# A change to a kernel

A Trainium2 kernel in raw Bass. Each change is traced through the code before it is run; then its result is given, and at the end why.

## The inputs

From the reference program:

~~~python
kernel_name = 'mk_adaln_d1_jaxref_r8_0e0a1a'
~~~

The reference program's inputs, by name, type and shape:

~~~text
L0_attn_hidden_states: float32 [32, 256, 128]
L0_attn_w_q: float32 [32, 128]
L0_attn_w_k: float32 [32, 128]
L0_attn_w_v: float32 [32, 128]
L0_attn_w_o: float32 [128, 32]
L0_attn_gate: float32 [1]
L0_attn_memory: float32 [32, 32]
L0_attn_memory_norm: float32 [32]
L0_ffn_w_gate: float32 [8, 128]
L0_ffn_W1: float32 [8, 128, 512]
L0_ffn_b1: float32 [8, 512]
L0_ffn_W2: float32 [8, 512, 128]
L0_ffn_b2: float32 [8, 128]
L0_c: float32 [32, 128]
L0_wmod: float32 [128, 768]
~~~

## The kernel

This version passes the check below. Parts that the changes do not touch are left out, as marked.

~~~python
import concourse.bass as bass
from concourse import mybir
from contextlib import ExitStack
import numpy as np
def build_adaln_block(nc, A):
    f32, f16 = mybir.dt.float32, mybir.dt.float16
    i32, u32 = mybir.dt.int32, mybir.dt.uint32
    ALU, ACT, AX = mybir.AluOpType, mybir.ActivationFunctionType, mybir.AxisListType
    ds = bass.ds
    BATCH, SEQ, D = 32, 256, 128
    DM = 32
    E, FF = 8, 512
    TOK = 128
    TILES = BATCH * SEQ // TOK
    PAIRS = BATCH // 2
    PT = 4
    W = D + 1
    LN_EPS, CLIP = 1e-5, 1e-6
    GROUPS = 3
    GPAIRS = (9, 5, 2)
    G0 = tuple(sum(GPAIRS[:g]) * PT for g in range(GROUPS))
    GT = tuple(n * PT for n in GPAIRS)
    GTM = max(GT)
    SLOT, SH = 2 * TOK, 2
    RING = 4
    ROUNDS = tuple(-(-(2 * TOK * n // SLOT + E - 1) // RING) for n in GT)
    ST = tuple(n * RING for n in ROUNDS)
    S0 = tuple(sum(ST[:g]) for g in range(GROUPS))
    SLOTS = sum(ST)
    BODY = 2 * RING
    TURNS = SLOTS // BODY
    JT = 2 * TOK * GTM // 2 // SLOT
    CH = 4
    CHUNKS = TILES // CH
    YRING = 8
    LN1 = (0, 2 * PT, TILES)
    MIX0, MIXES = ST[0] // BODY + 2, 2
    KB = FF // 128
    ctx = ExitStack()
    with ctx:
        def sb(name, shape, dt):
            return ctx.enter_context(nc.sbuf_tensor(name, shape, dt))
        def pb(name, shape, dt):
            return ctx.enter_context(nc.psum_tensor(name, shape, dt))
        def sem(name):
            return ctx.enter_context(nc.semaphore(name))
        X = sb("X", [128, TILES * D], f32)
        GA = sb("GA", [128, BATCH * D], f32)
        ROW = sb("ROW", [128, TILES * 2 * D], f16)
        ident = sb("ident", [128, 128], f32)
        mask = sb("mask", [128, 3 * TOK], f32)
        ones = sb("ones", [128, 128], f32)
        cT = sb("cT", [128, BATCH], f32)
        ce = sb("ce", [128, BATCH], f32)
        cs = sb("cs", [128, BATCH], f32)
        wmod = sb("wmod", [128, 6 * D], f32)
        modT = sb("modT", [128, 6 * BATCH], f32)
        gr = sb("gr", [BATCH, 4 * D], f32)
        wqk = sb("wqk", [128, 2 * DM], f32)
        wv = sb("wv", [DM, D], f32)
        woT = sb("woT", [DM, D], f32)
        memT = sb("memT", [DM, 4 * DM], f32)
        mn2 = sb("mn2", [4 * DM, 1], f32)
        gate = sb("gate", [128, 1], f32)
# ... lines 65 to 75 left out
        ATT = sb("ATT", [128, 8 * PT * D], f32)
        def attention(n, m=1):
            return ATT[:, n * PT * D:(n + m) * PT * D]
        XN, HT = (attention(n, 2).rearrange("p (b c) -> p b c", b=2) for n in (0, 2))
        EX = sb("EX", [128, SEQ], f32)
        RL = sb("RL", [128, SEQ], f32)
        SIG = sb("SIG", [128, 2, SEQ], f32)
        VP = sb("VP", [128, 2, PT, W], f32)
        AM = sb("AM", [128, 2, 3 * TOK], f32)
        DN = sb("DN", [128, 8], f32)
        RC = sb("RC", [128, 8], f32)
# ... lines 87 to 91 left out
        HH = sb("HH", [128, PT * TOK], f16)
        HL = sb("HL", [128, PT * TOK], f16)
        KT = sb("KT", [128, 2, SEQ], f32)
        identh = sb("identh", [128, 128], f16)
        wgh = sb("wgh", [128, 2 * E], f16)
        LGT = sb("LGT", [128, TILES * E], f32)
        RT = sb("RT", [128, 12, GTM * E], f32)
        RS = sb("RS", [128, 12, GTM], f32)
        RC16 = sb("RC16", [128, GTM * E], f16)
        CW = sb("CW", [128, 2, TILES], f32)
        POS = sb("POS", [128, 2 * TILES], u32)
        EXPT = sb("EXPT", [128, SLOTS], i32)
        KE = sb("KE", [128, 6, E], f32)
        CMP = sb("CMP", [128, max(ST) * E], f32)
        iotaf = sb("iotaf", [128, 512], f32)
        iota_e = sb("iota_e", [128, GTM * E], f32)
        iota_j = sb("iota_j", [128, E * JT], f32)
        iota_s = sb("iota_s", [128, max(ST) * E], f32)
        notfirst = sb("notfirst", [128, E * TILES], f32)
        upper = sb("upper", [128, 128], f16)
        onesh = sb("onesh", [128, 128], f16)
        WST = sb("WST", [128, 2, E * FF], f32)
        W1S, W2S = (WST[:, n, :].bitcast(f16) for n in range(2))
        WT = sb("WT", [128, 2 * FF], f32)
        YG = ROW[:].bitcast(f32)
# ... lines 117 to 121 left out
        zero = sb("zero", [128, 2 * D], f16)
        flag = sb("flag", [1, CHUNKS], f32)
        XR = sb("XR", [128, RING, SH * 2 * D], f16)
        XT = WT[:].bitcast(f16).rearrange("p (r c) -> p r c", r=4)
        G = attention(0, 4).rearrange("p (r c) -> p r c", r=2)
        GH, GL = (attention(n, 2).bitcast(f16).rearrange("p (r c) -> p r c", r=2) for n in (4, 6))
        YR = VP[:].rearrange("p a b c -> p (a b c)")[:, 0:RING * SH * D].rearrange("p (r c) -> p r c", r=RING)
# ... lines 129 to 137 left out
        xg = [nc.dram_tensor(f"slot_rows{g}", [ST[g] * SLOT, 2 * D], f16).ap() for g in range(GROUPS)]
        yg = [nc.dram_tensor(f"slot_out{g}", [ST[g] * SLOT, D], f32).ap() for g in range(GROUPS)]
        gsc = nc.dram_tensor("gate_rows", [BATCH, 2 * D], f32).ap()
# ... lines 141 to 143 left out
        const_ready, vset = sem("const_ready"), sem("vset")
        ones_ready = sem("ones_ready")
        c_exp, ln1_ln, ln1_exp, g_exp = sem("c_exp"), sem("ln1_ln"), sem("ln1_exp"), sem("g_exp")
        silu_ready, prep_mm, mod_ready = sem("silu_ready"), sem("prep_mm"), sem("mod_ready")
        ln1_var, ln1_ready, gr_ready, bnd_ready, bnd_all = (sem("ln1_var"), sem("ln1_ready"), sem("gr_ready"),
                                                           sem("bnd_ready"), sem("bnd_all"))
        w_ready = sem("w_ready")
        xn_ready, t1_done, hT_ready = sem("xn_ready"), sem("t1_done"), sem("hT_ready")
        qk_done, v_done, er_ready, vp_ready = sem("qk_done"), sem("v_done"), sem("er_ready"), sem("vp_ready")
        sig_ready, sc_done, am_ready, av_done = sem("sig_ready"), sem("sc_done"), sem("am_ready"), sem("av_done")
        rc_link, rc_ready, t1_ready, t2_ready = sem("rc_link"), sem("rc_ready"), sem("t1_ready"), sem("t2_ready")
        x1_link, var_ready, rs0_link, rs0_ready = sem("x1_link"), sem("var_ready"), sem("rs0_link"), sem("rs0_ready")
        rs_link, xn2_ready, t2x_done, h2t_ready = sem("rs_link"), sem("xn2_ready"), sem("t2x_done"), sem("h2t_ready")
        x_kept, rl_link, lg_done, lgt_ready, kt_ready = (sem("x_kept"), sem("rl_link"), sem("lg_done"), sem("lgt_ready"),
                                                         sem("kt_ready"))
        tb_done, hi_ready, lo_ready, row_ready, newton_link, qk_free = (sem("tb_done"), sem("hi_ready"), sem("lo_ready"), sem("row_ready"), sem("newton_link"), sem("qk_free"))
        w_in, zero_ready, zeroed, iota_done, rconst = (sem("w_in"), sem("zero_ready"), sem("zeroed"), sem("iota_done"),
                                                       sem("rconst"))
        wb_ready, wb_all, sw_ready, ws_step, ws_ready = (sem("wb_ready"), sem("wb_all"), sem("sw_ready"),
                                                         sem("ws_step"), sem("ws_ready"))
        r_link, z_ready, ez_ready, c_ready, rank_done, pos_ready, rbase_link = (
            sem("r_link"), sem("z_ready"), sem("ez_ready"), sem("c_ready"), sem("rank_done"), sem("pos_ready"),
            sem("rbase_link"))
        scattered = [sem(f"scattered{g}") for g in range(GROUPS)]
        xr_in = [sem(f"xr_in{k}") for k in range(RING)]
        y_out = [sem(f"y_out{k}") for k in range(RING)]
        gathered = [sem(f"gathered{n}") for n in range(2)]
        rows_in = sem("rows_in")
        gb_in, attention_over = sem("gb_in"), sem("attention_over")
        tr_done, xt_ready, up_done, g_ready, gh_ready, gl_ready, down_done, y_ready = (
            sem("tr_done"), sem("xt_ready"), sem("up_done"), sem("g_ready"), sem("gh_ready"), sem("gl_ready"),
            sem("down_done"), sem("y_ready"))
        mix_link, mixed = sem("mix_link"), sem("mixed")
        block = ctx.enter_context(nc.Block())
        def ge(eng, s, v):
            if isinstance(v, int) and v <= 0:
                return
            eng.wait_ge(s, v)
        def links(eng, s, base):
            n = [0]
            def link(ins):
                n[0] += 1
                ins.then_inc(s, 1)
                eng.wait_ge(s, base + n[0])
            return link
        def steps(eng, step, route, after={}):
            for p in range(-1, 3):
                step(p, p % 2)
                after.get(p, lambda: None)()
            for first, last in ((0, 4), (4, 6)):
                with eng.Fori(first, last) as n:
                    for k in range(2):
                        step(2 * n + 3 + k, 1 - k)
                if first == 0:
                    route(0)
            for p in range(PAIRS - 1, PAIRS + 2):
                step(p, p % 2)
                if p == sum(GPAIRS[:2]) + 1:
                    route(1)
            route(2)
        def ffn_loop(eng, stages, mix=None):
            offsets = [d for d, _, needs in stages if needs]
            def turn(n, steps=BODY, mix=None):
                static = isinstance(n, int)
                e = {}
                if offsets:
                    ks = [k for k in range(min(offsets), steps + max(offsets)) if not static or 0 <= BODY * n + k < SLOTS]
                    _, numbers = nc.values_load_multi_w_load_instructions(
                        EXPT[0:1, ds(BODY * n + ks[0], len(ks))], engines=[eng.engine], min_val=0, max_val=E - 1,
                        skip_runtime_bounds_check_because="a count of experts, clamped to E - 1 where it is made")
                    e = dict(zip(ks, numbers))
                for k in range(steps):
                    for d, run, needs in stages:
                        t, m = BODY * n + k + d, (k + d) // RING
                        if not static or 0 <= t < SLOTS:
                            run(t, (k + d) % RING, 2 * n + m, e.get(k + d))
                    if mix:
                        c = MIXES * (n - MIX0) + k // 4
                        mix(c, c, k % 4)
            for d, run, _ in stages:
                for t in range(d):
                    run(t, t, 0, None)
            turn(0)
            with eng.Fori(1, MIX0) as n:
                turn(n)
            with eng.Fori(MIX0, TURNS - 1) as n:
                turn(n, mix=mix)
            turn(TURNS - 1)
            tail = -min(d for d, _, _ in stages)
            if tail > 0:
                turn(TURNS, tail)
        def has(p):
            return not isinstance(p, int) or 0 <= p < PAIRS
        def product(kind, b, t, lo=0):
            o = (2 * kind + b) * 512 + t * W
            return psA[:, o + lo:o + W]
        LOCAL, MEMORY = 0, 1
        @block.sync
        def _(sp):
            sp.dma_start(cT[:], A["cT"]).then_inc(c_in, 16)
            sp.dma_start(wmod[:], A["wmod"]).then_inc(wmod_in, 16)
            xt = A["x"].rearrange("(t p) d -> p t d", p=128)
            Xv = X[:].rearrange("p (t d) -> p t d", d=D)
            sp.dma_start(Xv[:, 0:8, :], xt[:, 0:8, :]).then_inc(x_in[0], 16)
            for t, name in ((wqk, "wqkT"), (wv, "wv"), (woT, "woT"), (memT, "memT2"), (mn2, "mnorm2"), (gate, "gate"),
                            (wgT, "wgT")):
                sp.dma_start(t[:], A[name]).then_inc(small_in, 16)
            for n in range(1, 8):
                sp.dma_start(Xv[:, 8 * n:8 * n + 8, :], xt[:, 8 * n:8 * n + 8, :]).then_inc(x_in[n], 16)
            for n, name in enumerate(("W1", "W2")):
                sp.dma_start(WST[:, n, :].rearrange("p (k c) -> p k c", c=512), A[name].rearrange("p (k c) -> p k c", c=512)
                             ).then_inc(w_in, 16)
            sp.dma_start(b1T[:], A["b1T"]).then_inc(w_in, 16)
            sp.dma_start(b2B[:], A["b2"].rearrange("(o e) d -> o (e d)", o=1).broadcast_to([128, E * D])).then_inc(w_in, 16)
            sp.wait_ge(gr_ready, 1)
            sp.dma_start(gsc, gr[:, 0:2 * D]).then_inc(gr_out, 16)
            sp.wait_ge(gr_out, 16)
            sp.dma_start(GA[:].rearrange("p (b d) -> p b d", d=D),
                         gsc[:, 0:D].rearrange("(o b) d -> o b d", o=1).broadcast_to([128, BATCH, D])).then_inc(ga_in, 16)
            sp.wait_ge(zero_ready, 1)
            for g in range(GROUPS):
                sp.dma_start(xg[g].rearrange("(t p) d -> p t d", p=128),
                             zero[:].rearrange("p (o d) -> p o d", o=1).broadcast_to([128, ST[g] * SH, 2 * D])).then_inc(zeroed, 16)
            sp.wait_ge(x1_link, 2 * PAIRS - 1)
            sp.dma_start(GA[:].rearrange("p (b d) -> p b d", d=D),
                         gsc[:, D:2 * D].rearrange("(o b) d -> o b d", o=1).broadcast_to([128, BATCH, D])).then_inc(gb_in, 16)
            xgu = [t.rearrange("(n u t p) d -> n u p t d", p=128, t=SH, u=RING) for t in xg]
            ygu = [t.rearrange("(n u t p) d -> n u p t d", p=128, t=SH, u=RING) for t in yg]
            def load(g, m, k):
                n = sum(ROUNDS[:g]) + m
                ge(sp, tr_done, RING * (n - 1) + k + 1 if not isinstance(n, int) or n else 0)
                sp.dma_start(XR[:, k, :].rearrange("p (t d) -> p t d", t=SH), xgu[g][m, k]).then_inc(xr_in[k], 16)
            def store(g, m, k):
                n = sum(ROUNDS[:g]) + m
                sp.wait_ge(y_ready, RING * n + k + 1)
                sp.dma_start(ygu[g][m, k], YR[:, k, :].rearrange("p (t d) -> p t d", t=SH)).then_inc(y_out[k], 16)
            for g in range(GROUPS):
                sp.wait_ge(scattered[g], 16 * 2 * GT[g])
                for m in range(2):
                    for k in range(RING):
                        load(g, m, k)
                        if g:
                            store(g - 1, ROUNDS[g - 1] - 2 + m, k)
                with sp.Fori(2, ROUNDS[g]) as m:
                    for k in range(RING):
                        load(g, m, k)
                        store(g, m - 2, k)
            for m in range(2):
                for k in range(RING):
                    store(GROUPS - 1, ROUNDS[-1] - 2 + m, k)
            outv = A["out"].rearrange("(c t p) d -> c p t d", p=128, t=CH)
            with sp.Fori(0, CHUNKS) as c:
                sp.wait_ge(mixed, c + 1)
                sp.dma_start(outv[c], X[:, ds(c * CH * D, CH * D)].rearrange("p (t d) -> p t d", d=D)).then_inc(out_done, 16)
            sp.wait_ge(out_done, 16 * CHUNKS)
            for k in range(RING):
                sp.wait_ge(y_out[k], 16 * sum(ROUNDS))
        @block.gpsimd
        def _(pool):
# ... lines 303 to 320 left out
            lists = ((iota_e, GTM * E, [[0, GTM], [1, E]]), (iota_j, E * JT, [[0, E], [SLOT, JT]]),
                     (iota_s, max(ST) * E, [[1, max(ST)], [0, E]]))
            for n, (t, size, pattern) in enumerate(lists):
                if n:
# ... lines 325 to 351 left out
            def scatter(g):
                pool.wait_ge(pos_ready, g + 1)
                pool.wait_ge(row_ready, sum(GPAIRS[:g + 1]))
                for t in range(G0[g], G0[g] + GT[g]):
                    for k in range(2):
                        nc.gpsimd.indirect_dma_start(
                            xg[g], bass.IndirectOffsetOnAxis(ap=POS[:, k * TILES + t:k * TILES + t + 1], axis=0),
                            ROW[:, t * 2 * D:(t + 1) * 2 * D], None).then_inc(scattered[g], 16)
            def gather(c, g):
                if c >= YRING:
                    pool.wait_ge(mixed, c - YRING + 1)
                for k in range(2):
                    for t in range(CH):
                        o, i = ((c % YRING) * 2 * CH + k * CH + t) * D, k * TILES + c * CH + t
                        nc.gpsimd.indirect_dma_start(
                            YG[:, o:o + D], None, yg[g],
                            bass.IndirectOffsetOnAxis(ap=POS[:, i:i + 1], axis=0)).then_inc(gathered[c % 2], 16)
            def landed(c):
                pool.wait_ge(gathered[c % 2], 16 * 2 * CH * (c // 2 + 1))
                nc.gpsimd.memset(flag[:, c:c + 1], 0.0).then_inc(rows_in, 1)
            for g in range(GROUPS):
                scatter(g)
            for g in range(GROUPS):
                pool.wait_ge(scattered[g], 16 * 2 * GT[g])
            for g in range(GROUPS):
                for k in range(RING):
                    pool.wait_ge(y_out[k], 16 * sum(ROUNDS[:g + 1]))
                for c in range(G0[g] // CH, (G0[g] + GT[g]) // CH):
                    gather(c, g)
                    if c:
                        landed(c - 1)
            landed(CHUNKS - 1)
        @block.scalar
        def _(act):
            nc.scalar.preload_act_table_set("natural_log_exp_and_others")
            act.wait_ge(c_in, 16)
            nc.scalar.activation(ce[:], cT[:], ACT.Exp, scale=-1.0).then_inc(c_exp, 1)
            act.wait_ge(small_in, 16 * 7)
            nc.scalar.activation(gs[:, 0:1], gate[:], ACT.Exp, scale=-1.0).then_inc(g_exp, 1)
            def first_norm(n):
                a, b = LN1[n:n + 2]
                act.wait_ge(ln1_var, n + 1)
                nc.scalar.activation(sm[:, a:b], sm[:, 5 * TILES + a:5 * TILES + b], ACT.Ln).then_inc(ln1_ln, 1)
                act.wait_ge(ln1_ln, n + 1)
                nc.scalar.activation(rstd1[:, a:b], sm[:, a:b], ACT.Exp, scale=-0.5).then_inc(ln1_exp, 1)
            first_norm(0)
            def step(p, j):
                q, r = p - 1, p - 2
                if has(p):
                    ge(act, qk_done, p + 1)
                    ge(act, sig_ready, p)
                    nc.scalar.activation(RL[:], psQK[:, 0:SEQ], ACT.Relu, scale=-1.0).then_inc(rl_link, 1)
                    ge(act, rl_link, p + 1)
                    nc.scalar.activation(EX[:], RL[:], ACT.Exp, scale=-1.0).then_inc(er_ready, 1)
                    ge(act, sig_ready, p + 1)
                    for b in range(2):
                        last = nc.scalar.activation(KT[b * 64:b * 64 + DM, j, :], SIG[b * 64 + DM:b * 64 + 64, j, :],
                                                    ACT.Copy)
                    last.then_inc(kt_ready, 1)
                if has(q):
                    ge(act, rc_ready, q + 1)
                    ge(act, t2_ready, q)
                    for b in range(2):
                        for t in range(2):
                            c = 2 * b + t
                            last = nc.scalar.activation(T1[:, c * D:(c + 1) * D], product(MEMORY, b, t, 1), ACT.Copy,
                                                        scale=RC[:, 4 + c:5 + c])
                    last.then_inc(t1_ready, 1)
                if has(r):
                    ge(act, t2x_done, r + 1)
                    ge(act, lo_ready, r)
                    for b in range(2):
                        last = nc.scalar.activation(
                            H2T[:, b * SEQ:(b + 1) * SEQ], psH[:, b * SEQ:(b + 1) * SEQ], ACT.Identity,
                            bias=modT[:, ds(3 * BATCH + 2 * r + b, 1)], scale=modT[:, ds(4 * BATCH + 2 * r + b, 1)])
                    last.then_inc(h2t_ready, 1)
                    if isinstance(r, int) and r == 0:
                        act.wait_ge(bnd_all, 2)
                    ge(act, h2t_ready, r + 1)
                    ge(act, tb_done, r)
                    nc.scalar.activation(HH[:], H2T[:], ACT.Copy, scale=sx[:, 0:1]).then_inc(hi_ready, 1)
                if has(p):
                    ge(act, v_done, p + 1)
# ... lines 435 to 437 left out
                    nc.scalar.activation(VP[:, j, :, 1:W], psV[:].rearrange("p (t d) -> p t d", d=D),
                                         ACT.Copy).then_inc(vp_ready, 1)
                if has(p + 1):
                    if isinstance(p, int) and p == -1:
# ... lines 442 to 444 left out
                    for b in range(2):
                        last = nc.scalar.activation(
                            HT[:, 1 - j, b * SEQ:(b + 1) * SEQ], psX[:, b * SEQ:(b + 1) * SEQ], ACT.Identity,
                            bias=modT[:, ds(2 * (p + 1) + b, 1)], scale=modT[:, ds(BATCH + 2 * (p + 1) + b, 1)])
                    last.then_inc(hT_ready, 1)
                if has(r):
                    ge(act, tb_done, r + 1)
                    nc.scalar.activation(ROW[:, ds(r * PT * 2 * D, PT * 2 * D)], psH[:].bitcast(f16),
                                         ACT.Copy).then_inc(row_ready, 1)
                if has(q):
                    ge(act, x1_link, 2 * q + 2)
                    nc.scalar.activation(X[:, ds(q * PT * D, PT * D)], X1[:], ACT.Copy).then_inc(x_kept, 1)
                    ge(act, var_ready, q + 1)
                    nc.scalar.activation(s2[:, 1, :], s2[:, 0, :], ACT.Ln).then_inc(rs0_link, 1)
                    act.wait_ge(rs0_link, q + 1)
                    nc.scalar.activation(s2[:, 2, :], s2[:, 1, :], ACT.Exp, scale=-0.5).then_inc(rs0_ready, 1)
            def route(g):
                ge(act, z_ready, g + 1)
                nc.scalar.activation(RT[:, 1, :], RT[:, 0, :], ACT.Exp).then_inc(ez_ready, 1)
            steps(act, step, route, {0: lambda: first_norm(1)})
            def turned(t, k, n, e):
                ge(act, tr_done, t + 1)
                ge(act, up_done, t - 3)
                nc.scalar.activation(XT[:, k, :], psT[k % 2][:, 0:2 * SLOT], ACT.Copy).then_inc(xt_ready, 1)
            def gelu(t, k, n, e):
                ge(act, up_done, t + 1)
                ge(act, gl_ready, t - 1)
                for m in range(KB):
                    last = nc.scalar.activation(G[:, k % 2, m * SLOT:(m + 1) * SLOT],
                                                psU[k % 2][m // 2][:, m % 2 * SLOT:(m % 2 + 1) * SLOT],
                                                ACT.Gelu, bias=b1T[:, ds(e * KB + m, 1)], scale=sw[:, 2:3])
                last.then_inc(g_ready, 1)
            act.wait_ge(ws_ready, E)
            act.wait_ge(pos_ready, 1)
            ffn_loop(act, ((1, turned, False), (0, gelu, True)))
        TOP, TINY = 2.0 ** 14, 2.0 ** -40
        def pow2(link, out, x):
            link(nc.vector.tensor_scalar(out.bitcast(i32), x.bitcast(i32), 0x7F800000, None, ALU.bitwise_and))
        @block.vector
        def _(dve):
            link = links(dve, vset, 0)
            dve.wait_ge(c_exp, 1)
            link(nc.vector.tensor_scalar(ce[:], ce[:], 1.0, None, ALU.add))
            link(nc.vector.reciprocal(ce[:], ce[:]))
            nc.vector.tensor_tensor(cs[:], cT[:], ce[:], ALU.mult).then_inc(silu_ready, 1)
            m = [sm[:, k * TILES:(k + 1) * TILES] for k in range(6)]
            def moments(link, sv, mean, d, v, a, out):
                link(nc.vector.tensor_tensor(mean, sv[:, 1, :], sv[:, 4, :], ALU.add))
                link(nc.vector.tensor_tensor(d, sv[:, 1, :], sv[:, 4, :], ALU.subtract))
                link(nc.vector.tensor_tensor(v, sv[:, 2, :], sv[:, 5, :], ALU.add))
                link(nc.vector.tensor_scalar(mean, mean, 0.5, None, ALU.mult))
                link(nc.vector.scalar_tensor_tensor(out=d, in0=d, scalar=0.25, in1=d, op0=ALU.mult, op1=ALU.mult))
                link(nc.vector.tensor_scalar(v, v, 1.0 / D, LN_EPS, ALU.mult, ALU.add))
                return nc.vector.tensor_tensor(out, v, d, ALU.add)
            def newton(link, y, v, a):
                link(nc.vector.scalar_tensor_tensor(out=a, in0=y, scalar=-0.5, in1=v, op0=ALU.mult, op1=ALU.mult))
                link(nc.vector.tensor_tensor(a, a, y, ALU.mult))
                return nc.vector.scalar_tensor_tensor(out=y, in0=a, scalar=1.5, in1=y, op0=ALU.add, op1=ALU.mult)
            def statistics(n):
                a, b = LN1[n:n + 2]
                for t in range(a, b):
                    if t % 8 == 0:
                        dve.wait_ge(x_in[t // 8], 16)
                    last = nc.vector.bn_stats(st1[:, t * 6:t * 6 + 6], X[:, t * D:t * D + D])
                link(last)
                sv = st1[:, 6 * a:6 * b].rearrange("p (t k) -> p k t", k=6)
                moments(link, sv, mean1[:, a:b], m[1][:, a:b], m[2][:, a:b], m[3][:, a:b], m[5][:, a:b]).then_inc(ln1_var, 1)
            def refine(n):
                a, b = LN1[n:n + 2]
                dve.wait_ge(ln1_exp, n + 1)
                link(newton(link, rstd1[:, a:b], m[5][:, a:b], m[3][:, a:b]))
# ... lines 516 to 520 left out
            nc.vector.tensor_reduce(bnd[:, 0:1], modT[:, 3 * BATCH:4 * BATCH], AX.X, ALU.max,
                                    apply_absolute_value=True).then_inc(mod_ready, 1)
            nc.vector.tensor_reduce(bnd[:, 1:2], modT[:, 4 * BATCH:5 * BATCH], AX.X, ALU.max,
                                    apply_absolute_value=True)
            nc.vector.tensor_reduce(bnd[:, 2:3], wgT[:], AX.X, ALU.max, apply_absolute_value=True).then_inc(bnd_ready, 1)
            dve.wait_ge(g_exp, 1)
            link(nc.vector.tensor_scalar(gs[:, 0:1], gs[:, 0:1], 1.0, None, ALU.add))
# ... lines 528 to 535 left out
            def norm(out, x, mean, rstd):
                return nc.vector.tensor_scalar(out, x, mean, rstd, ALU.subtract, ALU.mult)
            def step(p, j):
# ... lines 539 to 567 left out
                if has(p + 1):
                    ge(dve, t1_done, p)
                    for t in range(PT):
                        last = norm(XN[:, 1 - j, t * D:(t + 1) * D], X[:, ds((p + 1) * PT * D + t * D, D)],
                                    mean1[:, ds((p + 1) * PT + t, 1)], rstd1[:, ds((p + 1) * PT + t, 1)])
                    last.then_inc(xn_ready, 1)
                if has(q):
# ... lines 575 to 580 left out
                if has(q):
# ... lines 582 to 584 left out
                    tv = T2[:].rearrange("p (b t d) -> p b t d", b=2, t=2)
                    gv = GA[:, ds(2 * q * D, 2 * D)].rearrange("p (b o d) -> p b o d", b=2, o=1).broadcast_to([128, 2, 2, D])
                    nc.vector.tensor_tensor(tv, tv, gv, ALU.mult).then_inc(x1_link, 1)
                if has(r):
# ... lines 589 to 591 left out
                if has(q):
                    ge(dve, x1_link, 2 * q + 1)
                    ge(dve, x_kept, q)
                    nc.vector.tensor_tensor(X1[:], X[:, ds(q * PT * D, PT * D)], T2[:], ALU.add).then_inc(x1_link, 1)
                if has(r):
                    ge(dve, lg_done, r + 1)
# ... lines 598 to 610 left out
            def route(g):
                link = route_link
                gt, first, n = GT[g], G0[g], GT[g] * E
                flat = lambda k: RT[:, k, 0:n]
                te = lambda k: flat(k).rearrange("p (t e) -> p t e", e=E)
                et = lambda k: flat(k).rearrange("p (e t) -> p e t", t=gt)
                turned = lambda k: flat(k).rearrange("p (e t) -> p t e", t=gt)
                row = lambda k: RS[:, k, 0:gt]
                wide = lambda k: row(k).rearrange("p (t o) -> p t o", o=1).broadcast_to([128, gt, E])
                tt, ts, stt = nc.vector.tensor_tensor, nc.vector.tensor_scalar, nc.vector.scalar_tensor_tensor
                lg = LGT[:, first * E:(first + gt) * E].rearrange("p (t e) -> p t e", e=E)
                dve.wait_ge(lgt_ready, sum(GPAIRS[:g + 1]))
                dve.wait_ge(rconst, 1 + GROUPS)
                link(nc.vector.tensor_reduce(row(0), lg, AX.X, ALU.max))
# ... lines 625 to 627 left out
                def best(src, top, mask_, value):
                    link(nc.vector.tensor_reduce(row(top), te(src), AX.X, ALU.max))
                    link(tt(te(4), te(src), wide(top), ALU.is_equal))
                    link(stt(out=flat(5), in0=flat(4), scalar=-float(E), in1=iota_e[:, 0:n], op0=ALU.mult, op1=ALU.add))
                    link(nc.vector.tensor_reduce(row(5), te(5), AX.X, ALU.min))
                    link(tt(te(mask_), te(5), wide(5), ALU.is_equal))
# ... lines 634 to 637 left out
                nc.vector.tensor_tensor(RC16[:, 0:n], flat(2), flat(3), ALU.add).then_inc(c_ready, 1)
                tt(CW[:, 0, first:first + gt], row(3), row(2), ALU.mult)
                tt(CW[:, 1, first:first + gt], row(4), row(2), ALU.mult)
                ge(dve, rank_done, g + 1)
                tot = psH[:, 0:n].rearrange("p (t e) -> p e t", e=E)
                link(nc.vector.tensor_copy(et(7), tot))
                link(nc.vector.tensor_tensor_scan(flat(8), notfirst[:, E * first:E * (first + gt)], flat(7), 0.0, ALU.mult, ALU.add))
                full = RT[:, 9, 0:E * JT].rearrange("p (e j) -> p e j", j=JT)
                link(tt(full, et(8)[:, :, gt - 1:gt].broadcast_to([128, E, JT]),
                        iota_j[:].rearrange("p (e j) -> p e j", j=JT), ALU.is_gt))
                link(nc.vector.tensor_reduce(KE[:, 0, :], full, AX.X, ALU.add))
                link(nc.vector.tensor_tensor_scan(KE[:, 1, :], ones[:, 0:E], KE[:, 0, :], 0.0, ALU.mult, ALU.add))
                link(tt(KE[:, 2, :], KE[:, 1, :], KE[:, 0, :], ALU.subtract))
                link(tt(flat(9), flat(8), flat(7), ALU.subtract))
                link(stt(out=et(10), in0=KE[:, 2, :].rearrange("p (e o) -> p e o", o=1).broadcast_to([128, E, gt]),
                         scalar=float(SLOT), in1=et(9), op0=ALU.mult, op1=ALU.add))
                tt(te(11), psV[:, 0:n].rearrange("p (t e) -> p t e", e=E), turned(10), ALU.add).then_inc(rbase_link, 1)
                ge(dve, rbase_link, g + 1)
                both = lambda k: RT[:, k:k + 2, 0:n].rearrange("p k (t e) -> p k t e", e=E)
                place = te(11).rearrange("p (o t) e -> p o t e", o=1).broadcast_to([128, 2, gt, E])
                link(tt(both(4), both(2), place, ALU.mult))
                link(nc.vector.tensor_reduce(RS[:, 6:8, 0:gt], both(4), AX.X, ALU.add))
                nc.vector.tensor_copy(POS[:].rearrange("p (k t) -> p k t", k=2)[:, :, first:first + gt], RS[:, 6:8, 0:gt])
                cmp = CMP[:, 0:ST[g] * E].rearrange("p (s e) -> p s e", e=E)
                link(tt(cmp, KE[:, 1, :].rearrange("p (o e) -> p o e", o=1).broadcast_to([128, ST[g], E]),
                        iota_s[:, 0:ST[g] * E].rearrange("p (s e) -> p s e", e=E), ALU.is_le))
                link(nc.vector.tensor_reduce(iotaf[:, 0:ST[g]], cmp, AX.X, ALU.add))
                ts(EXPT[:, S0[g]:S0[g] + ST[g]], iotaf[:, 0:ST[g]], E - 1.0, None, ALU.min).then_inc(pos_ready, 1)
            def gates_and_scales():
                g0, g1 = gr[:, 0:2 * D], gr[:, 2 * D:4 * D]
# ... lines 668 to 687 left out
            def other_statistics():
                statistics(1)
                refine(1)
            def weight_bounds():
                dve.wait_ge(w_in, 64)
                for n in range(2):
                    nc.vector.tensor_reduce(wb[:, n:n + 1], WST[:, n, :], AX.X, ALU.max, apply_absolute_value=True)
                nc.vector.tensor_reduce(wb[:, 2:3], b1T[:], AX.X, ALU.max, apply_absolute_value=True).then_inc(wb_ready, 1)
            def weight_scales():
                dve.wait_ge(wb_all, 1)
# ... lines 698 to 700 left out
                                                    op0=ALU.mult, op1=ALU.add))
                pow2(link, sw[:, 9:12], sw[:, 5:8])
                link(nc.vector.reciprocal(sw[:, 12:15], sw[:, 9:12]))
                link(nc.vector.tensor_scalar(sw[:, 0:2], sw[:, 12:14], TOP, None, ALU.mult))
                link(nc.vector.tensor_scalar(sw[:, 3:4], sw[:, 14:15], TOP, None, ALU.mult))
                link(nc.vector.scalar_tensor_tensor(out=sw[:, 2:3], in0=sw[:, 9:10], scalar=TOP ** -2, in1=sx[:, 5:6],
                                                    op0=ALU.mult, op1=ALU.mult))
                nc.vector.scalar_tensor_tensor(out=sw[:, 4:5], in0=sw[:, 10:11], scalar=TOP ** -2, in1=sw[:, 11:12],
                                               op0=ALU.mult, op1=ALU.mult).then_inc(sw_ready, 1)
            steps(dve, step, route, {-1: gates_and_scales, 0: other_statistics, 1: weight_bounds, 2: weight_scales})
            def split(t, k, n, e):
                ge(dve, g_ready, t + 1)
                ge(dve, down_done, t - 1)
                nc.vector.tensor_scalar(GH[:, k % 2, :], G[:, k % 2, :], sw[:, 3:4], None, ALU.mult).then_inc(gh_ready, 1)
                ge(dve, gh_ready, t + 1)
                nc.vector.scalar_tensor_tensor(out=GL[:, k % 2, :], in0=G[:, k % 2, :], scalar=sw[:, 3:4],
                                               in1=GH[:, k % 2, :], op0=ALU.mult, op1=ALU.subtract).then_inc(gl_ready, 1)
            def rows(t, k, n, e):
                ge(dve, down_done, t + 1)
                ge(dve, y_out[k], 16 * n)
                halves = lambda ap: ap.rearrange("p (h d) -> p h d", h=SH)
                bias = b2B[:, ds(e * D, D)].rearrange("p (o d) -> p o d", o=1).broadcast_to([128, SH, D])
                nc.vector.scalar_tensor_tensor(out=halves(YR[:, k, :]), in0=halves(psD[k % 2][:, 0:SH * D]),
                                               scalar=sw[:, 4:5], in1=bias, op0=ALU.mult, op1=ALU.add).then_inc(y_ready, 1)
            def mix(c, place, part):
                y = YG[:, ds(place * 2 * CH * D, 2 * CH * D)].rearrange("p (k t d) -> p k t d", k=2, t=CH)
                if part == 0:
                    ge(dve, rows_in, c + 1)
                    cw = CW[:, :, ds(c * CH, CH)].rearrange("p k (t o) -> p k t o", o=1).broadcast_to([128, 2, CH, D])
                    nc.vector.tensor_tensor(y, y, cw, ALU.mult).then_inc(mix_link, 1)
                    return
                ge(dve, mix_link, 3 * c + part)
                if part == 1:
                    nc.vector.tensor_tensor(y[:, 0], y[:, 0], y[:, 1], ALU.add).then_inc(mix_link, 1)
                elif part == 2:
                    yb = y[:, 0].rearrange("p (b t) d -> p b t d", t=2)
                    gb = GA[:, ds(c * CH // 2 * D, CH // 2 * D)].rearrange("p (b o d) -> p b o d", o=1, d=D)\
                        .broadcast_to([128, CH // 2, 2, D])
                    nc.vector.tensor_tensor(yb, yb, gb, ALU.mult).then_inc(mix_link, 1)
                else:
                    x = X[:, ds(c * CH * D, CH * D)].rearrange("p (t d) -> p t d", d=D)
                    nc.vector.tensor_tensor(x, x, y[:, 0], ALU.add).then_inc(mixed, 1)
            dve.wait_ge(gb_in, 16)
            ffn_loop(dve, ((-1, split, False), (-3, rows, True)), mix)
            for first, last in ((MIXES * (TURNS - 1 - MIX0), YRING), (YRING, CHUNKS)):
                with dve.Fori(first, last) as c:
                    for part in range(4):
                        mix(c, c - first // YRING * YRING, part)
        @block.tensor
        def _(pe):
            mm = nc.tensor.matmul
            pe.wait_ge(wmod_in, 16)
            pe.wait_ge(silu_ready, 1)
            pe.wait_ge(ones_ready, 1)
            for k in range(6):
                mm(psX[:, k * BATCH:(k + 1) * BATCH], wmod[:, k * D:(k + 1) * D], cs[:], start=True, stop=True)
            for n, k in enumerate((2, 5)):
                mm(psQK[0:BATCH, n * D:(n + 1) * D], cs[:], wmod[:, k * D:(k + 1) * D], start=True, stop=True)
            pe.wait_ge(small_in, 16 * 7)
            mm(psV[:, 0:D], wv[:], woT[:], start=True, stop=True)
            mm(psV[:, D:2 * D], memT[:], woT[:], start=True, stop=True)
            mm(psV[:, 256:257], ones[0:DM, :], mn2[0:DM, :], start=True, stop=True).then_inc(prep_mm, 1)
            pe.wait_ge(const_ready, 5)
            def step(p, j):
                q, r = p - 1, p - 2
                if has(q):
                    ge(pe, sc_done, q + 1)
                    ge(pe, t2_ready, q)
                    for b in range(2):
                        for t in range(2):
                            mm(product(MEMORY, b, t), SIG[b * 64:b * 64 + DM, 1 - j, t * TOK:(t + 1) * TOK],
                               memo[b * 64:b * 64 + DM, :], start=True, stop=True)
                if has(p):
                    if isinstance(p, int) and p == 0:
# ... lines 775 to 779 left out
                    for b in range(2):
                        last = mm(psQK[b * 64:(b + 1) * 64, 0:SEQ], wqk[:], HT[:, j, b * SEQ:(b + 1) * SEQ],
                                  start=True, stop=True)
                    last.then_inc(qk_done, 1)
                if has(q):
                    ge(pe, vp_ready, q + 1)
                    for b in range(2):
                        ge(pe, am_ready, 2 * q + b + 1)
                        am, v = AM[:, b, :], VP[:, 1 - j, 2 * b:2 * b + 2, :]
                        mm(product(LOCAL, b, 0), am[:, 0:TOK], v[:, 0, :], start=True, stop=True)
                        mm(product(LOCAL, b, 1), am[:, TOK:SEQ], v[:, 0, :], start=True, stop=False)
                        last = mm(product(LOCAL, b, 1), am[:, SEQ:SEQ + TOK], v[:, 1, :], start=False, stop=True)
                    last.then_inc(av_done, 1)
                if has(r):
# ... lines 794 to 798 left out
                if has(p):
                    ge(pe, vp_ready, p)
                    for t in range(PT):
                        last = mm(psV[:, t * D:(t + 1) * D], HT[:, j, t * TOK:(t + 1) * TOK], wvo[:], start=True, stop=True)
                    last.then_inc(v_done, 1)
                if has(p + 1):
# ... lines 805 to 812 left out
                if has(p):
                    ge(pe, kt_ready, p + 1)
                    ge(pe, t2_ready, p)
                    for b in range(2):
                        qT, kT = (t[b * 64:b * 64 + DM, j, :] for t in (SIG, KT))
                        o = b * 512
                        mm(psS[:, o:o + SEQ], kT[:, 0:TOK], qT, start=True, stop=True)
                        last = mm(psS[:, o + SEQ:o + SEQ + TOK], kT[:, TOK:SEQ], qT[:, TOK:SEQ], start=True, stop=True)
                    last.then_inc(sc_done, 1)
                if has(r):
# ... lines 823 to 826 left out
                    for t in range(PT):
                        h, l, o = HH[:, t * TOK:(t + 1) * TOK], HL[:, t * TOK:(t + 1) * TOK], SEQ + t * E
                        mm(psQK[:, o:o + E], h, wgh[:, 0:E], start=True, stop=False)
                        mm(psQK[:, o:o + E], h, wgh[:, E:2 * E], start=False, stop=False)
                        last = mm(psQK[:, o:o + E], l, wgh[:, 0:E], start=False, stop=True)
                    last.then_inc(lg_done, 1)
                    ph = psH[:].bitcast(f16)
                    for t in range(PT):
                        for n, part in enumerate((HH, HL)):
                            last = nc.tensor.transpose(ph[:, (2 * t + n) * D:(2 * t + n + 1) * D],
                                                       part[:, t * TOK:(t + 1) * TOK], identh[:])
                    last.then_inc(tb_done, 1)
            def route(g):
                pe.wait_ge(c_ready, g + 1)
                pe.wait_ge(vp_ready, min(PAIRS, sum(GPAIRS[:g + 1]) + 2))
                pe.wait_ge(row_ready, sum(GPAIRS[:g + 1]))
                n = GT[g] * E
                mm(psV[:, 0:n], upper[:], RC16[:, 0:n], start=True, stop=True)
                mm(psH[:, 0:n], onesh[:], RC16[:, 0:n], start=True, stop=True).then_inc(rank_done, 1)
                pe.wait_ge(rbase_link, g + 1)
            steps(pe, step, route)
            def turn(t, k, n, e):
                ge(pe, xr_in[k], 16 * (n + 1))
                ge(pe, xt_ready, t - 1)
                for h in range(SH):
                    for c in range(2):
                        i, o = (2 * h + c) * D, (2 * c + h) * TOK
                        last = nc.tensor.transpose(psT[k % 2][:, o:o + TOK], XR[:, k, i:i + D], identh[:])
                last.then_inc(tr_done, 1)
            def up(t, k, n, e):
                ge(pe, xt_ready, t + 1)
                ge(pe, g_ready, t - 1)
                for m in range(KB):
                    o = psU[k % 2][m // 2][:, m % 2 * SLOT:(m % 2 + 1) * SLOT]
                    for c, (a, b) in enumerate(((0, 0), (0, 1), (1, 0))):
                        last = mm(o, W1S[:, ds(e * 2 * FF + a * FF + m * 128, 128)], XT[:, k, b * SLOT:(b + 1) * SLOT],
                                  start=(c == 0), stop=(c == 2))
                last.then_inc(up_done, 1)
            def down(t, k, n, e):
                ge(pe, gl_ready, t + 1)
                ge(pe, y_ready, t - 1)
                for h in range(SH):
                    for m in range(KB):
                        i = m * SLOT + h * TOK
                        for c, (a, b) in enumerate(((GH, 0), (GH, 1), (GL, 0))):
                            last = mm(psD[k % 2][:, h * D:(h + 1) * D], a[:, k % 2, i:i + TOK],
                                      W2S[:, ds(e * 2 * FF + b * FF + m * D, D)],
                                      start=(m == 0 and c == 0), stop=(m == KB - 1 and c == 2))
                last.then_inc(down_done, 1)
# ... lines 876 to 881 left out
def kernel(**inputs):
# ... lines 883 to 901 left out
    A = {k: nc.dram_tensor("in_" + k, v.shape, mybir.dt.float32, kind="ExternalInput").ap() for k, v in arrays.items()}
    A["out"] = nc.dram_tensor("out", (8192, 128), mybir.dt.float32, kind="ExternalOutput").ap()
# ... lines 904 to 907 left out
~~~

## The check

Each version is built for the chip and then run in the instruction-level simulator with its race detector on. The run must end, and the outputs must be finite and agree with the reference within bounds. A version can fail by a data race, a semaphore race, a deadlock, NaN or inf, wrong values, a read of memory that it has not written, or a refusal by the build. The simulator fills memory that was never written with NaN and refuses most reads of bytes that still belong to an earlier tile. The race detector takes semaphore waits and drains, with what follows from them, as order. Queue order serves between TensorE's matmuls and transposes, except in the row-tile case below; on another engine it does not order a compute instruction's write after an earlier compute instruction's read, whatever the distance. It also counts as data races, when nothing orders them, two engines on one PSUM bank and 32-partition quadrant, reads included; two matmuls from different row tiles of one tiling mode into one bank and quadrant; and two Pool instructions in which different Q7 cores both read or both write the same 16 partitions, the cores being counted from each operand's start partition. A wait on an engine's compute instruction covers its earlier compute instructions. Most reads of SBUF or PSUM bytes last written under another tensor's name are refused, padding included.

## Change 1, to the kernel above

~~~diff
--- before.py
+++ after.py
@@ -17,7 +17,7 @@
     W = D + 1
     LN_EPS, CLIP = 1e-5, 1e-6
     GROUPS = 3
-    GPAIRS = (9, 5, 2)
+    GPAIRS = (9, 4, 3)
     G0 = tuple(sum(GPAIRS[:g]) * PT for g in range(GROUPS))
     GT = tuple(n * PT for n in GPAIRS)
     GTM = max(GT)
~~~

### Trace

1. The diff has one hunk: `GPAIRS = (9, 5, 2)` becomes `(9, 4, 3)`. It touches the derived `G0`, `GT`, `GTM`, `ROUNDS`, `ST`, `S0`, `SLOTS`, `TURNS`, `MIX0`, `JT`; the DRAM shapes of `xg` and `yg`; the sizes of `EXPT`, `CMP`, `RT`, `iota_*`; every wait on `sum(GPAIRS[:g + 1])`; and the test in `steps` that places `route(1)`.

2. Derived numbers. `GT` goes from (36, 20, 8) to (36, 16, 12), and `G0` from (0, 36, 56) to (0, 36, 52). `ROUNDS` is ceil((n + 7)/4): before 11, 7, 4; after ceil(43/4) = 11, ceil(23/4) = 6, ceil(19/4) = 5. The sum stays 22. `ST` becomes (44, 24, 20), `S0` (0, 44, 68), `SLOTS` 88, `TURNS` 11.

3. Does any buffer grow? `GTM` is 36 and `max(ST)` is 44 in both versions, `JT` is 36·256//2//256 = 18, and `EXPT` has 88 columns. The SBUF sizes are therefore identical. Only `slot_rows1/2` and `slot_out1/2` in DRAM change, from 28 and 16 slots to 24 and 20. Space is no concern.

4. Does the slot count suffice per group? Group 2 has 12 tiles of 128 tokens, two choices each, so 3072 rows are 12 full slots, plus at most 7 for partly filled experts: 19, against 20. Group 1 needs at most 16 + 7 = 23, against 24. Both fit.

5. Loops over groups elsewhere. In `sync`, `sp.Fori(2, ROUNDS[g])` runs 9, 4 and 3 trips, all positive. The chunk ranges in the gather are 0..8, 9..12 and 13..15, which cover 16 chunks. `MIX0` = 44//8 + 2 = 7, unchanged. These indices hold.

6. Now `steps`, by hand. The first part runs p = -1, 0, 1, 2. `Fori(0, 4)` gives p = 2n + 3 + k, so 3..10, and then `route(0)` is emitted. `Fori(4, 6)` gives p = 11..14. The static tail `range(PAIRS - 1, PAIRS + 2)` gives p = 15, 16, 17.

7. Where is `route(1)` placed? The line is `if p == sum(GPAIRS[:2]) + 1: route(1)`. Before, 9 + 5 + 1 = 15, the first tail value, so it was called. After, 9 + 4 + 1 = 14. Does the tail ever reach 14? It does not: 14 is the last trip of `Fori(4, 6)`, whose only hook is `if first == 0: route(0)`. So `route(1)` is called on no engine, and `route(2)` follows p = 17 directly.

8. Could the three engines stay consistent, since all of them drop it? The waits use the absolute `g + 1`. On PE, `route(2)` begins `pe.wait_ge(c_ready, g + 1)`, that is 3. The printed increment of `c_ready` is one per vector `route`, on the `RC16` add. With calls for g = 0 and g = 2 only, it can reach 2 at most. PE never passes this line.

9. On ACT, `route(2)` has `ge(act, z_ready, g + 1)`, again 3. The `z_ready` increment lies in left-out lines of the vector `route`, so its exact place is unseen. On the vector engine, `ge(dve, rank_done, g + 1)` asks for 3, while `rank_done` is incremented only by the PE `route` after its `c_ready` wait. One increment came from `route(0)`, so `rank_done` stays at 1. The vector engine cannot pass that wait even if every left-out line completes.

10. What follows: `pos_ready` stays at 1. Pool finishes `scatter(0)` and stops at `pool.wait_ge(pos_ready, 2)` in `scatter(1)`. SP stops at `sp.wait_ge(scattered[1], 16 * 2 * GT[1])`, which is 512. PE never enters its FFN work, so `tr_done` gets no increments. Nothing outside this ring raises `c_ready`.

11. Could a race come earlier, now that steps 16 and 17 follow 15 without the routing between them? Those steps carry the same pair-numbered waits as the looped trips, which run step to step with no `route` in between, for example `ge(act, tb_done, r + 1)` before `psH` is read. Dropping the routing removes users of `psV` and `psH` and adds none, though its waits go too. Some step lines are left out, but nothing printed opens a new overlap.

12. Weighing: shapes, space and slot capacity hold, so the build should go through. The missing `route(1)` leaves PE waiting for `c_ready` 3 with at most 2 increments, and the vector engine for `rank_done` 3 with 1, on every schedule. The forecast is a hang once the attention phase ends, before any FFN slot is computed.

Verdict before the run: it deadlocks (chance of passing: 2 in 100).

### Result

The version deadlocked.

~~~text
DeadlockException: Deadlock detected!
simulate(): machine quiescent with 18 timeline(s) still parked — deadlock:
  core 0 I-1986: parked on SemWait { wait: SyncWait { sync_type: semaphore, id: 175, ant_name: Some("z_ready"), wait_mode: sem_ge_imm, wait_value: Some(3), wait_reg: None }, receive_overhead_ns: 8 }
  core 0 I-4273: parked on SemWait { wait: SyncWait { sync_type: semaphore, id: 176, ant_name: Some("ez_ready"), wait_mode: sem_ge_imm, wait_value: Some(3), wait_reg: None }, receive_overhead_ns: 7 }
  core 0 I-5779: parked on SemWait { wait: SyncWait { sync_type: semaphore, id: 177, ant_name: Some("c_ready"), wait_mode: sem_ge_imm, wait_value: Some(3), wait_reg: None }, receive_overhead_ns: 12 }
[cut]
~~~

## Trying a fix

Step 7 found it: `route(1)` is never called, its pair being 14. So `z_ready`, `ez_ready` and `c_ready` are each awaited at 3, one call short; the list is cut there. The repair must call `route(1)` after the second loop, which ends at pair 14.

~~~diff
--- before.py
+++ after.py
@@ -195,10 +195,7 @@
                     for k in range(2):
                         step(2 * n + 3 + k, 1 - k)
-                if first == 0:
-                    route(0)
+                route(first // 4)
             for p in range(PAIRS - 1, PAIRS + 2):
                 step(p, p % 2)
-                if p == sum(GPAIRS[:2]) + 1:
-                    route(1)
             route(2)
         def ffn_loop(eng, stages, mix=None):
~~~

The loops end at p = 10 and p = 14, so `route(0)` follows r = 8 and `route(1)` follows r = 12, the last pairs of their groups. PE then asks `vp_ready` for 15, which step 14 supplies. The surroundings match those of `route(0)`, and `rbase_link` guards `psV` and `psH` before step 15. Slot totals stay 88. The remaining risk is a left-out line that assumes the old split, which seems small. Chance of passing: 90 in 100.

The patched version passed the check.

The run confirms that `route(first // 4)` cures the fault: the check passes with the split (9, 4, 3), though the patched version was not run on a chip. No wait was added. Given up is the test on `sum(GPAIRS[:2]) + 1`; both hooks now rest on the bounds `((0, 4), (4, 6))`, which are not derived from `GPAIRS`. A split with more than 9 pairs in the first group, or more than 13 in the first two, needs those bounds or the place of the hooks mended too.

## Why change 1 failed

A wait for a count that no instruction delivers never ends; the rule comes from the code's absolute waits on `g + 1`. Before the change, 9 + 5 + 1 = 15 was the tail's first value, so the hook ran. A chip would hang too (not run); the Trainium skill's page "Debugging Trainium Hangs" names unsatisfiable semaphore waits as a cause.

The trace in hindsight. The forecast was right, by the real cause. Step 7 decided it, and steps 8 and 9 counted the waits. The recount of `ROUNDS` (11, 6, 5), `ST`, `SLOTS` 88 and the slot capacity holds, and the patched version passes with these numbers. Step 10 is false about SP: in group 0, `load(0, 1, 0)` already waits for `tr_done` 1, which PE never raises, so by the code SP stops there and never reaches the wait on `scattered[1]`. Step 9 holds that the vector engine cannot pass the wait on `rank_done`, but step 12 has it stop there; the message shows a wait on `ez_ready`, likely that engine's in a left-out line, in which case it stopped earlier. Step 11 rested partly on left-out lines of `step`; the shown part of the message names no race.

To carry over. When a constant that partitions work is changed, run every place that compares a loop index with its sums, and check that the index is still visited by the static part of the loop; a hook that is silently skipped leaves absolute semaphore waits short.
